# A change to a kernel

A Trainium2 kernel in raw Bass. Each change is traced through the code before it is run; then its result is given, and at the end why.

## The inputs

The reference program's inputs, by name, type and shape:

~~~text
L0_attn_X: float32 [2, 1024, 512]
L0_attn_W_in: float32 [1536, 512]
L0_attn_b_in: float32 [1536]
L0_attn_W_out: float32 [512, 512]
L0_attn_b_out: float32 [512]
L0_ffn_gate_w: float32 [512, 1536]
L0_ffn_up_w: float32 [512, 1536]
L0_ffn_down_w: float32 [1536, 512]
L0_ffn_gate_scale: float32 [1536]
L0_ffn_up_scale: float32 [1536]
L0_ffn_down_scale: float32 [512]
~~~

## The kernel

This version passes the check below. Parts that the changes do not touch are left out, as marked.

~~~python
from contextlib import ExitStack
import numpy as np
import concourse.bass as bass
from concourse import mybir
P = 128
B, S, D, I = 2, 1024, 512, 1536
KC = D // P
IB = I // P
CH = 512
NCH = B * S // CH
TPC = CH // P
NT = B * S // P
TPB = S // P
ROT = D // 2
HALF = ROT // 2
IPP = KC
NPI = IB // IPP
F32 = mybir.dt.float32
F16 = mybir.dt.float16
BF16 = mybir.dt.bfloat16
U32 = mybir.dt.uint32
ALU = mybir.AluOpType
ACT = mybir.ActivationFunctionType
AX_X = mybir.AxisListType.X
RMAX = bass.bass_isa.ReduceOp.max
RADD = bass.bass_isa.ReduceOp.add
LN_EPS = 1e-5
EXPONENT = 0x7F800000
HALF_BIT = 0x00400000
MAGIC_UP = float(2 ** 20)
MAGIC_MIN = 1.5 * 2.0 ** 14
TINY = 2.0 ** -60
F16_MAX = 65504.0
PIECES = ([("k", 0), ("v", 0)] + [(w, n) for n in range(NPI) for w in "gu"]
          + [("d", 0), ("q", 0), ("d", 1), ("d", 2), ("o", 0)])
PIECE = {key: n for n, key in enumerate(PIECES)}
QUANT = [key for key in PIECES if key[0] in "gud"]
NRAW = 3
ROUND_KV = [1, 1, 1, 1, 2, 2, 2, 2]
ROUND_GU = [2, 2, 2, 2, 2, 1, 2, 1, 2, 2, 0, 0]
def round_range(step):
    counts = ROUND_KV + ROUND_GU
    n = sum(counts[:step])
    return n, n + counts[step]
RING_A = ([("gate", 0, i) for i in range(IB)] + [("q", 0, m) for m in range(KC)] + [("asum", 0, 0)]
          + [("gate", 1, i) for i in range(IB)] + [("q", 1, m) for m in range(KC)])
KV_TILES = [[(w, c, t) for t in range(TPC) for w in "kv"] for c in range(2)]
UP_BLOCKS = [("up", 0, i) for i in range(IB)]
RING_B_REST = ([("down", 0, t) for t in range(TPC)] + [("out", 0, t) for t in range(TPC)]
               + [("up", 1, i) for i in range(IB)]
               + [("down", 1, t) for t in range(TPC)] + [("out", 1, t) for t in range(TPC)])
RING_B = [KV_TILES[0] + KV_TILES[1] + UP_BLOCKS + RING_B_REST,
          KV_TILES[0] + UP_BLOCKS + KV_TILES[1] + RING_B_REST]
PLACE_A = {key: n for n, key in enumerate(RING_A)}
PLACE_B = [{key: n for n, key in enumerate(ring)} for ring in RING_B]
NA, NB = 2, 4
def at_a(kind, j, n):
    return (j // 2) * len(RING_A) + PLACE_A[(kind, j % 2, n)]
def at_b(kind, j, n):
    return (j // 2) * len(RING_B[0]) + PLACE_B[j // 2][(kind, j % 2, n)]
def quant_at(key, k):
    return QUANT.index(key) * KC + k
def build(nc, x, w_in_t, b_qc, b_k, b_v, w_out_t, b_out, gate_w, up_w, down_w, gate_s, up_s, down_s,
          cos_f, sin_f, cos_t, sin_t, out):
    with ExitStack() as ctx:
        def sb(name, shape, dt=F32):
            return ctx.enter_context(nc.sbuf_tensor(name, shape, dt))
        def psum(name, shape, dt=F32):
            return ctx.enter_context(nc.psum_tensor(name, shape, dt))
        def sem(name):
            return ctx.enter_context(nc.semaphore(name))
        wg = sb("wg", [P, KC, I], F16)
        wu = sb("wu", [P, KC, I], F16)
        wd = sb("wd", [P, IB, D], BF16)
        wi_hi = sb("wi_hi", [P, KC, 3 * D], F16)
        wi_lo = sb("wi_lo", [P, KC, 3 * D], F16)
        wo_hi = sb("wo_hi", [P, KC, D], F16)
        wo_lo = sb("wo_lo", [P, KC, D], F16)
        raw = sb("raw", [P, NRAW, KC, D])
        gg = raw[:, 2, :, :]
        xt_hi = sb("xt_hi", [P, 2, KC, CH], F16)
        xt_lo = sb("xt_lo", [P, 2, KC, CH], F16)
        x_in = sb("x_in", [P, TPC, D])
        q32 = x_in
        xn = sb("xn", [P, 2, D])
        xn_hl = sb("xn_hl", [P, 2, 2, D], F16)
        bn6 = sb("bn6", [P, 2, 6])
        mv = sb("mv", [P, NT, 2])
        veps = sb("veps", [P, NT])
        rstd = sb("rstd", [P, NT])
        shift = sb("shift", [P, NT])
        cosf = sb("cosf", [P, S])
        sinf = sb("sinf", [P, S])
        cost = sb("cost", [P, TPB, HALF])
        sint = sb("sint", [P, TPB, HALF])
        bk_row = sb("bk_row", [P, D])
        bv_row = sb("bv_row", [P, D])
        bo_row = sb("bo_row", [P, D])
        ds_row = sb("ds_row", [P, D])
        kv_or_y = sb("kv_or_y", [P, 4, D])
        kk = kv_or_y[:, 0:2, :]
        vv = kv_or_y[:, 2, :]
        square = kv_or_y[:, 3, :]
        y_halves = kv_or_y[:, :, :].rearrange("p a e -> p (a e)").bitcast(F16)
        y_hi = y_halves[:, 0:KC * CH].rearrange("p (m t) -> p m t", m=KC)
        y_lo = y_halves[:, KC * CH:2 * KC * CH].rearrange("p (m t) -> p m t", m=KC)
        kcos = sb("kcos", [P, 2, HALF])
        ksin = sb("ksin", [P, 2, HALF])
        ksq = sb("ksq", [P, NT])
        krn = sb("krn", [P, NT])
        kv_sum = sb("kv_sum", [P, D])
        fu_hi = sb("fu_hi", [P, IB, CH], F16)
        fu_lo = sb("fu_lo", [P, IB, CH], F16)
        gate_work = sb("gate_work", [P, 4, CH])
        silu_g = gate_work[:, 0:2, :]
        fuse = gate_work[:, 2:4, :]
        qtmp = gate_work[:, 0:3, :]
        yy = sb("yy", [P, 3, D])
        magic = yy
        xf = sb("xf", [P, 2, D])
        xb = sb("xb", [P, 2, D])
        msum = xb
        ident = sb("ident", [P, P], F16)
        ones = sb("ones", [P, 1])
        mhalf = sb("mhalf", [P, 2])
        gs = sb("gs", [P, IB])
        ngs = sb("ngs", [P, IB])
        us = sb("us", [P, IB])
        nus = sb("nus", [P, IB])
        bq = sb("bq", [P, KC])
        ssq = sb("ssq", [P, 13, KC])
        ssqp = sb("ssqp", [P, 13])
        norm2 = sb("norm2", [P, 13])
        rnorm = sb("rnorm", [P, 13])
        mx = sb("mx", [P, 8])
        mr = sb("mr", [P, 8])
        room = sb("room", [P, 2])
        qmax = sb("qmax", [P, 2])
        inv = sb("inv", [P, 16])
        scl = sb("scl", [P, 16])
        asum = sb("asum", [P, 2, KC])
        asc = sb("asc", [P, 2, KC])
        ring_a = [psum(f"ring_a{n}", [P, 512]) for n in range(NA)]
        ring_b = [psum(f"ring_b{n}", [P, 512]) for n in range(NB)]
        turn = [psum(f"turn{n}", [P, 2, KC, P], F16) for n in range(2)]
        x_landed = [sem(f"x_landed{n}") for n in range(4)]
        xf_landed = [sem(f"xf_landed{n}") for n in range(2)]
        raw_landed = [sem(f"raw_landed{n}") for n in range(NRAW)]
        small_landed = sem("small_landed")
        table_t_landed = sem("table_t_landed")
        table_f_landed = sem("table_f_landed")
        out_stored = [sem(f"out_stored{n}") for n in range(3)]
        ident_zero = sem("ident_zero")
        ident_ready = sem("ident_ready")
        consts_ready = sem("consts_ready")
        stats_ready = sem("stats_ready")
        veps_ready = sem("veps_ready")
        rstd_ready = sem("rstd_ready")
        xn_ready = sem("xn_ready")
        xn_hi_ready = sem("xn_hi_ready")
        xn_lo_ready = sem("xn_lo_ready")
        turned = sem("turned")
        xt_ready = sem("xt_ready")
        a_full = sem("a_full")
        b_full = sem("b_full")
        v_ready = sem("v_ready")
        scaled_up = sem("scaled_up")
        rounded = sem("rounded")
        w_hi_ready = sem("w_hi_ready")
        w_lo_ready = sem("w_lo_ready")
        wd_ready = sem("wd_ready")
        squares_ready = sem("squares_ready")
        ssqp_ready = sem("ssqp_ready")
        rnorm_ready = sem("rnorm_ready")
        part_max = sem("part_max")
        all_max = sem("all_max")
        x_shifted = sem("x_shifted")
        scale_ready = sem("scale_ready")
        k_rotated = sem("k_rotated")
        k_ready = sem("k_ready")
        ksq_ready = sem("ksq_ready")
        krn_ready = sem("krn_ready")
        kv_ready = sem("kv_ready")
        kv_added = sem("kv_added")
        asum_ready = sem("asum_ready")
        asc_ready = sem("asc_ready")
        silu_ready = sem("silu_ready")
        fuse_ready = sem("fuse_ready")
        fu_hi_ready = sem("fu_hi_ready")
        fu_lo_ready = sem("fu_lo_ready")
        q_ready = sem("q_ready")
        q_rotated = sem("q_rotated")
        y_hi_ready = sem("y_hi_ready")
        y_lo_ready = sem("y_lo_ready")
        down_ready = sem("down_ready")
        g_ready = sem("g_ready")
        xb_ready = sem("xb_ready")
        y_ready = sem("y_ready")
        yg_ready = sem("yg_ready")
        out_ready = sem("out_ready")
        dve_done = sem("dve_done")
        pool_done = sem("pool_done")
        NORMS = [("k", [("k", 0)]), ("v", [("v", 0)])] + [(f"f{n}", [("g", n), ("u", n)]) for n in range(NPI)] \
            + [("q", [("q", 0)]), ("o", [("o", 0)])]
        ORD = {name: n for n, (name, _) in enumerate(NORMS)}
        MAXIMA = [("scales", 0, 3), ("a0", 3, 1), ("a1", 4, 1)]
        COL = {name: first for name, first, _ in MAXIMA}
        MORD = {name: n for n, (name, _, _) in enumerate(MAXIMA)}
        SC = {"k": 0, "v": 1, "f0": 2, "f1": 3, "f2": 4, "q": 5, "o": 6, "y0": 7, "y1": 8}
        NORMS_AT = {2: "f1", 6: "f2", 9: "q"}
        SUMMED = [key for _, pieces in NORMS for key in pieces]
        def raw_of(key):
            return raw[:, PIECE[key] % NRAW, :, :]
        def wait_raw(eng, key):
            eng.wait_ge(raw_landed[PIECE[key] % NRAW], 16 * (PIECE[key] // NRAW + 1))
        def raw_source(key):
            kind, n = key
            if kind in "qkv":
                c = "qkv".index(kind) * D
                return w_in_t[:, c:c + D].rearrange("(k p) e -> p k e", p=P)
            if kind == "o":
                return w_out_t.rearrange("(k p) e -> p k e", p=P)
            if kind == "d":
                return down_w[n * D:(n + 1) * D, :].rearrange("(k p) e -> p k e", p=P)
            src = gate_w if kind == "g" else up_w
            return src[:, n * D:(n + 1) * D].rearrange("(k p) i -> p k i", p=P)
        def split_of(key):
            kind = key[0]
            if kind == "o":
                return wo_hi[:, :, :], wo_lo[:, :, :], 3
            c = "qkv".index(kind) * D
            return wi_hi[:, :, c:c + D], wi_lo[:, :, c:c + D], "kvq".index(kind)
        def wait_converted(eng, key):
            if key in QUANT:
                eng.wait_ge(rounded, quant_at(key, KC - 1) + 1)
            else:
                eng.wait_ge(w_lo_ready, KC * (split_of(key)[2] + 1))
        block = ctx.enter_context(nc.Block())
        @block.sync
        def _(sp):
            def load_x(t):
                if t >= 4:
                    sp.wait_ge(xn_ready, t - 3)
                if t >= 2 * TPC and t % TPC == 0:
                    sp.wait_ge(y_hi_ready, KC * (t // TPC - 1))
                    sp.wait_ge(y_lo_ready, KC * (t // TPC - 1))
                sp.dma_start(x_in[:, t % 4, :], x[t * P:(t + 1) * P, :]).then_inc(x_landed[t % 4], 16)
            def load_piece(n):
                if n >= NRAW:
                    wait_converted(sp, PIECES[n - NRAW])
                sp.dma_start(raw[:, n % NRAW, :, :], raw_source(PIECES[n])).then_inc(raw_landed[n % NRAW], 16)
            def load_xf(t):
                if t >= 2:
                    sp.wait_ge(out_ready, t - 1)
                sp.dma_start(xf[:, t % 2, :], x[t * P:(t + 1) * P, :]).then_inc(xf_landed[t % 2], 16)
            def store(t):
                sp.wait_ge(out_ready, t + 1)
                sp.dma_start(out[t * P:(t + 1) * P, :], yy[:, t % 3, :]).then_inc(out_stored[t % 3], 16)
            for t in range(4):
                load_x(t)
            load_piece(0)
            load_piece(1)
            load_piece(2)
            for dst, src in ((gs, gate_s), (us, up_s), (bq, b_qc)):
                sp.dma_start(dst[:, :], src).then_inc(small_landed, 16)
            for row, src in ((bk_row, b_k), (bv_row, b_v), (ds_row, down_s), (bo_row, b_out)):
                sp.dma_start(row[:, :], src.rearrange("(a e) -> a e", a=1).broadcast_to([P, D]))\
                    .then_inc(small_landed, 16)
            for t in range(TPC, 2 * TPC):
                load_x(t)
            sp.dma_start(cost[:, :, :], cos_t).then_inc(table_t_landed, 16)
            sp.dma_start(sint[:, :, :], sin_t).then_inc(table_t_landed, 16)
            for n in range(3, 9):
                load_piece(n)
            sp.dma_start(cosf[:, :], cos_f).then_inc(table_f_landed, 16)
            sp.dma_start(sinf[:, :], sin_f).then_inc(table_f_landed, 16)
            for n in range(9, len(PIECES)):
                load_piece(n)
            load_xf(0)
            load_xf(1)
            for j in range(NCH):
                for t in range(j * TPC, (j + 1) * TPC):
                    if j < NCH - 2:
                        load_x(t + 2 * TPC)
                    store(t)
                    if t + 2 < NT:
                        load_xf(t + 2)
            for n in range(3):
                sp.wait_ge(out_stored[n], 16 * len(range(n, NT, 3)))
        @block.gpsimd
        def _(pool):
            own = [0]
            def done(ins):
                own[0] += 1
                ins.then_inc(pool_done, 1)
                return own[0]
            pool.memset(ident[:, :], 0.0).then_inc(ident_zero, 1)
            pool.memset(ones[:, :], 1.0).then_inc(consts_ready, 1)
            pool.memset(mhalf[:, :], -0.5).then_inc(consts_ready, 1)
            pool.wait_ge(ident_zero, 1)
            pool.affine_select(out=ident[:, :], in_=ident[:, :], compare_op=ALU.not_equal, fill=1.0, base=0,
                               pattern=[[-1, P]], channel_multiplier=1).then_inc(ident_ready, 1)
            pool.wait_ge(consts_ready, 2)
            def rsqrt_var(t):
                pool.wait_ge(stats_ready, t + 1)
                n = done(pool.tensor_scalar(veps[:, t:t + 1], mv[:, t, 1:2], LN_EPS, 1.0, ALU.add, ALU.mult))
                pool.wait_ge(pool_done, n)
                pool.tensor_tensor(rstd[:, t:t + 1], veps[:, t:t + 1], mhalf[:, 0:1], ALU.pow).then_inc(rstd_ready, 1)
            def xn_low(t):
                pool.wait_ge(xn_hi_ready, t + 1)
                pool.tensor_tensor(xn_hl[:, t % 2, 1, :], xn[:, t % 2, :], xn_hl[:, t % 2, 0, :], ALU.subtract)\
                    .then_inc(xn_lo_ready, 1)
            def shift_of(t):
                pool.wait_ge(rstd_ready, t + 1)
                done(pool.tensor_scalar(shift[:, t:t + 1], mv[:, t, 0:1], rstd[:, t:t + 1], -1.0, ALU.mult, ALU.mult))
            def norm_step(j, step):
                if step < TPC:
                    rsqrt_var(j * TPC + step)
                if 1 <= step:
                    xn_low(j * TPC + step - 1)
                    shift_of(j * TPC + step - 1)
            def norms(name):
                pieces = NORMS[ORD[name]][1]
                c, n = PIECE[pieces[0]], len(pieces)
                cols = slice(c, c + n)
                pool.wait_ge(ssqp_ready, ORD[name] + 1)
                m = done(pool.partition_all_reduce(norm2[:, cols], ssqp[:, cols], P, RADD))
                pool.wait_ge(pool_done, m)
                more = (1.25, 3.0) if n == 2 else (1.0, TINY)
                m = done(pool.tensor_scalar(norm2[:, cols], norm2[:, cols], more[0], more[1], ALU.mult, ALU.add))
                pool.wait_ge(pool_done, m)
                pool.tensor_tensor(rnorm[:, cols], norm2[:, cols], mhalf[:, 0:n], ALU.pow).then_inc(rnorm_ready, 1)
            def maximum(name):
                c, n = COL[name], MAXIMA[MORD[name]][2]
                pool.wait_ge(part_max, MORD[name] + 1)
                pool.partition_all_reduce(mr[:, c:c + n], mx[:, c:c + n], P, RMAX).then_inc(all_max, 1)
            def rotate_k(t):
                if t == 0:
                    pool.wait_ge(table_t_landed, 32)
                else:
                    pool.wait_ge(k_rotated, 2 * t)
                pool.wait_ge(k_ready, t + 1)
                k = kk[:, t % 2, 0:ROT].rearrange("p (a f) -> p a f", a=2)
                c, s = cost[:, t % TPB, :], sint[:, t % TPB, :]
                for a in range(2):
                    done(pool.tensor_tensor(kcos[:, a, :], k[:, a, :], c, ALU.mult))
                    n = done(pool.tensor_tensor(ksin[:, a, :], k[:, a, :], s, ALU.mult))
                norm_k(t)
                pool.wait_ge(pool_done, n)
                pool.tensor_tensor(k[:, 0, :], kcos[:, 0, :], ksin[:, 1, :], ALU.subtract).then_inc(k_rotated, 1)
                pool.tensor_tensor(k[:, 1, :], kcos[:, 1, :], ksin[:, 0, :], ALU.add).then_inc(k_rotated, 1)
            def norm_k(t):
                pool.wait_ge(ksq_ready, t + 1)
                n = done(pool.tensor_tensor(krn[:, t:t + 1], ksq[:, t:t + 1], mhalf[:, 0:1], ALU.pow))
                pool.wait_ge(pool_done, n)
                pool.tensor_scalar(krn[:, t:t + 1], krn[:, t:t + 1], 1e12, 0.0, ALU.min, ALU.max)\
                    .then_inc(krn_ready, 1)
            def add_kv(t):
                pool.wait_ge(kv_ready, t + 1)
                if t % TPB == 0:
                    if t:
                        pool.wait_ge(a_full, at_a("asum", 0, 0) + 1)
                    pool.tensor_copy(kv_sum[:, :], kk[:, t % 2, :]).then_inc(kv_added, 1)
                else:
                    pool.wait_ge(kv_added, t)
                    pool.tensor_tensor(kv_sum[:, :], kv_sum[:, :], kk[:, t % 2, :], ALU.add).then_inc(kv_added, 1)
            def kv(j):
                for t in range(j * TPC, (j + 1) * TPC):
                    rotate_k(t)
                    if t % TPC:
                        add_kv(t - 1)
                add_kv(t)
# ... lines 373 to 387 left out
            def rotate_q(j):
# ... lines 389 to 394 left out
                pool.wait_ge(q_ready, KC * j + 2)
                done(pool.tensor_tensor(qtmp[:, 0, :], q32[:, 0, :], c, ALU.mult))
                done(pool.tensor_tensor(qtmp[:, 1, :], q32[:, 1, :], s, ALU.mult))
                n = done(pool.tensor_tensor(qtmp[:, 2, :], q32[:, 0, :], s, ALU.mult))
                pool.wait_ge(pool_done, n)
                pool.tensor_tensor(q32[:, 0, :], qtmp[:, 0, :], qtmp[:, 1, :], ALU.subtract).then_inc(q_rotated, 1)
                pool.wait_ge(q_rotated, 2 * j + 1)
                n = done(pool.tensor_tensor(qtmp[:, 0, :], q32[:, 1, :], c, ALU.mult))
                pool.wait_ge(pool_done, n)
                pool.tensor_tensor(q32[:, 1, :], qtmp[:, 0, :], qtmp[:, 2, :], ALU.add).then_inc(q_rotated, 1)
            def residual(t):
                if t == 0:
                    pool.wait_ge(small_landed, 16 * 7)
                pool.wait_ge(x_shifted, t + 1)
                pool.tensor_tensor(xb[:, t % 2, :], xb[:, t % 2, :], bo_row[:, :], ALU.add).then_inc(xb_ready, 1)
            def finish(t):
                pool.wait_ge(yg_ready, t + 1)
                pool.tensor_tensor(yy[:, t % 3, :], yy[:, t % 3, :], xf[:, t % 2, :], ALU.add).then_inc(out_ready, 1)
            def fuse_low(j, i):
                n = IB * j + i
                pool.wait_ge(fuse_ready, n + 1)
                pool.wait_ge(fu_hi_ready, n + 1)
                pool.tensor_tensor(fu_lo[:, i, :], fuse[:, n % 2, :], fu_hi[:, i, :], ALU.subtract)\
                    .then_inc(fu_lo_ready, 1)
            for step in range(TPC + 1):
                norm_step(0, step)
            norms("k")
            norms("v")
# ... lines 423 to 425 left out
                elif j == 2:
                    kv(j)
                for i in range(IB):
                    if j == 0 and i:
                        fuse_low(j, i - 1)
                    if 1 <= j < NCH - 1 and i < TPC + 1:
                        norm_step(j + 1, i)
                    if j == 0 and i in NORMS_AT:
                        norms(NORMS_AT[i])
                if j == 0:
                    fuse_low(j, IB - 1)
                if j == 2:
                    kv(j + 1)
                rotate_q(j)
                if j == 0:
                    norms("o")
                if j % 2 == 0:
                    maximum(f"a{j // 2}")
                first = j * TPC
                residual(first)
                residual(first + 1)
                for t in range(first, first + TPC):
                    finish(t)
                    if t + 2 < first + TPC:
                        residual(t + 2)
        @block.scalar
        def _(act):
            def xn_high(t):
                act.wait_ge(xn_ready, t + 1)
                if t >= 2:
                    act.wait_ge(turned, t - 1)
                nc.scalar.activation(xn_hl[:, t % 2, 0, :], xn[:, t % 2, :], ACT.Copy).then_inc(xn_hi_ready, 1)
            def evacuate_turned(t):
                act.wait_ge(turned, t + 1)
                c = (t % TPC) * P
                nc.scalar.activation(xt_hi[:, (t // TPC) % 2, :, c:c + P], turn[t % 2][:, 0, :, :], ACT.Copy)
                nc.scalar.activation(xt_lo[:, (t // TPC) % 2, :, c:c + P], turn[t % 2][:, 1, :, :], ACT.Copy)\
                    .then_inc(xt_ready, 1)
            def sum_squares(key):
                wait_raw(act, key)
                kind, n = key
                if kind in "gu":
                    dst = (wg if kind == "g" else wu)[:, :, n * D:(n + 1) * D]
                else:
                    dst = split_of(key)[0]
                for k in range(KC):
                    nc.scalar.activation(dst[:, k, :], raw_of(key)[:, k, :], ACT.Square,
                                         accum_out=ssq[:, PIECE[key], k:k + 1]).then_inc(squares_ready, 1)
            def scale_up(n0, n1):
                for n in range(n0, n1):
                    key, k = QUANT[n // KC], n % KC
                    if k == 0:
                        if key[0] in "gu":
                            sum_squares(key)
                        wait_raw(act, key)
                    if n >= 3:
                        act.wait_ge(rounded, n - 2)
                    nc.scalar.activation(magic[:, n % 3, :], raw_of(key)[:, k, :], ACT.Copy, scale=MAGIC_UP)\
                        .then_inc(scaled_up, 1)
            def weight_high(key, col):
                hi, _, _ = split_of(key)
                act.wait_ge(scale_ready, col + 1)
                act.wait_ge(squares_ready, KC * (SUMMED.index(key) + 1))
                for k in range(KC):
                    nc.scalar.activation(hi[:, k, :], raw_of(key)[:, k, :], ACT.Copy,
                                         scale=scl[:, SC[key[0]]:SC[key[0]] + 1]).then_inc(w_hi_ready, 1)
            def scale_down(n):
                act.wait_ge(rounded, KC * (QUANT.index(("d", n)) + 1))
                nc.scalar.activation(wd[:, n * KC:(n + 1) * KC, :], wd[:, n * KC:(n + 1) * KC, :], ACT.Copy,
                                     scale=inv[:, SC[f"f{n}"]:SC[f"f{n}"] + 1]).then_inc(wd_ready, 1)
            def square_k(t):
                act.wait_ge(k_ready, t + 1)
                if t:
                    act.wait_ge(ksq_ready, t)
                nc.scalar.activation(square[:, :], kk[:, t % 2, :], ACT.Square, accum_out=ksq[:, t:t + 1])\
                    .then_inc(ksq_ready, 1)
            def silu_gate(j, i):
                n = IB * j + i
                act.wait_ge(a_full, at_a("gate", j, i) + 1)
                if n >= 2:
                    act.wait_ge(fuse_ready, n - 1)
                nc.scalar.activation(silu_g[:, n % 2, :], ring_a[at_a("gate", j, i) % NA][:, :], ACT.Silu,
                                     scale=ngs[:, i:i + 1]).then_inc(silu_ready, 1)
            def fuse_high(j, i):
                n = IB * j + i
                act.wait_ge(fuse_ready, n + 1)
                nc.scalar.activation(fu_hi[:, i, :], fuse[:, n % 2, :], ACT.Copy).then_inc(fu_hi_ready, 1)
            def gate_up(j):
                for i in range(IB):
                    silu_gate(j, i)
                    if i:
                        fuse_high(j, i - 1)
                    if j == 0:
                        if i + 1 < IB:
                            scale_up(*round_range(TPB + i + 1))
                        if i == 7:
                            sum_squares(("q", 0))
                        if i == 9:
                            scale_down(0)
                        if i == 10:
                            weight_high(("q", 0), ORD["q"])
                    elif j + 1 < NCH:
                        if 2 <= i < 2 + TPC:
                            xn_high((j + 1) * TPC + i - 2)
                        if 6 <= i < 6 + TPC:
                            evacuate_turned((j + 1) * TPC + i - 6)
                fuse_high(j, IB - 1)
            def shift_x(t):
                act.wait_ge(xf_landed[t % 2], 16 * (t // 2 + 1))
                if t >= 2:
                    act.wait_ge(y_ready, t - 1)
                nc.scalar.activation(xb[:, t % 2, :], xf[:, t % 2, :], ACT.Identity, bias=shift[:, t:t + 1],
                                     scale=rstd[:, t:t + 1]).then_inc(x_shifted, 1)
            def take_q(j):
                act.wait_ge(xn_ready, min(TPC * (j + 2), NT))
                for m in range(KC):
                    if j == 0:
                        n = round_range(TPB + IB - 1)[1] + 2 * m
                        scale_up(n, min(n + 2, len(QUANT) * KC))
                        if m == 1:
                            scale_down(1)
                    a = at_a("q", j, m)
                    act.wait_ge(a_full, a + 1)
                    nc.scalar.activation(q32[:, m, :], ring_a[a % NA][:, :], ACT.Identity, bias=bq[:, m:m + 1],
                                         scale=inv[:, SC["q"]:SC["q"] + 1]).then_inc(q_ready, 1)
            def y_high(j):
                act.wait_ge(asc_ready, j // 2 + 1)
                for m in (2, 3, 0, 1):
                    if m < 2:
                        act.wait_ge(q_rotated, 2 * j + m + 1)
                    else:
                        act.wait_ge(q_ready, KC * j + m + 1)
                    nc.scalar.activation(y_hi[:, m, :], q32[:, m, :], ACT.Copy, scale=asc[:, j // 2, m:m + 1])\
                        .then_inc(y_hi_ready, 1)
            def silu_down(j):
                for t in range(j * TPC, (j + 1) * TPC):
                    act.wait_ge(down_ready, t + 1)
                    nc.scalar.activation(gg[:, t % TPC, :], gg[:, t % TPC, :], ACT.Silu, scale=-1.0)\
                        .then_inc(g_ready, 1)
            xn_high(0)
# ... lines 566 to 577 left out
            for j in range(NCH):
# ... lines 579 to 598 left out
                if j % 2 == 0:
                    a = at_a("asum", j, 0)
                    act.wait_ge(a_full, a + 1)
                    nc.scalar.activation(asum[:, j // 2, :], ring_a[a % NA][:, 0:KC], ACT.Copy)\
                        .then_inc(asum_ready, 1)
                y_high(j)
# ... lines 605 to 610 left out
        def _(dve):
            own = [0]
            def done(ins):
                own[0] += 1
                ins.then_inc(dve_done, 1)
                return own[0]
            def then(ins):
                dve.wait_ge(dve_done, done(ins))
            def statistics(t):
                dve.wait_ge(x_landed[t % 4], 16 * (t // 4 + 1))
                then(dve.bn_stats(bn6[:, t % 2, :], x_in[:, t % 4, :]))
                dve.bn_aggr(mv[:, t, :], bn6[:, t % 2, :]).then_inc(stats_ready, 1)
            def normalise(t):
                dve.wait_ge(rstd_ready, t + 1)
                dve.wait_ge(stats_ready, t + 1)
                if t >= 2:
                    dve.wait_ge(xn_lo_ready, t - 1)
                dve.tensor_scalar(xn[:, t % 2, :], x_in[:, t % 4, :], mv[:, t, 0:1], rstd[:, t:t + 1],
                                  ALU.subtract, ALU.mult).then_inc(xn_ready, 1)
            def xn_low(t):
                dve.wait_ge(xn_hi_ready, t + 1)
                dve.wait_ge(xn_ready, t + 1)
                dve.tensor_tensor(xn_hl[:, t % 2, 1, :], xn[:, t % 2, :], xn_hl[:, t % 2, 0, :], ALU.subtract)\
                    .then_inc(xn_lo_ready, 1)
            def norm_step(j, step):
                if step < TPC:
                    statistics(j * TPC + step)
                if 1 <= step < TPC + 1:
                    normalise(j * TPC + step - 1)
            def add_squares(name):
                pieces = NORMS[ORD[name]][1]
                c, n = PIECE[pieces[0]], len(pieces)
                dve.wait_ge(squares_ready, KC * (SUMMED.index(pieces[-1]) + 1))
                dve.tensor_reduce(ssqp[:, c:c + n], ssq[:, c:c + n, :], AX_X, ALU.add).then_inc(ssqp_ready, 1)
            def power_of(ap):
                then(dve.tensor_scalar(ap.bitcast(U32), ap.bitcast(U32), EXPONENT, None, ALU.bitwise_and))
            def piece_scale(kind):
                c, r = SC[kind], rnorm[:, PIECE[(kind, 0)]:PIECE[(kind, 0)] + 1]
                dve.wait_ge(rnorm_ready, ORD[kind] + 1)
                power_of(r)
                then(dve.tensor_scalar(scl[:, c:c + 1], r, 2.0 ** 15, None, ALU.mult))
                dve.reciprocal(inv[:, c:c + 1], scl[:, c:c + 1]).then_inc(scale_ready, 1)
            def weight_low(key):
                _, lo, n = split_of(key)
                hi, _, _ = split_of(key)
                dve.wait_ge(scale_ready, ORD[key[0]] + 1)
                for k in range(KC):
                    dve.wait_ge(w_hi_ready, KC * n + k + 1)
                    dve.scalar_tensor_tensor(lo[:, k, :], raw_of(key)[:, k, :], scl[:, SC[key[0]]:SC[key[0]] + 1],
                                             hi[:, k, :], ALU.mult, ALU.subtract).then_inc(w_lo_ready, 1)
            def small_maxima():
                for c, src in enumerate((gs, us, bq)):
                    ins = dve.tensor_reduce(mx[:, c:c + 1], src[:, :], AX_X, ALU.max, apply_absolute_value=True)
                    if c < 2:
                        done(ins)
                dve.wait_ge(dve_done, own[0])
                ins.then_inc(part_max, 1)
            def ffn_room():
                dve.wait_ge(all_max, MORD["scales"] + 1)
                then(dve.tensor_tensor(room[:, 0:1], mr[:, 0:1], mr[:, 1:2], ALU.mult))
                then(dve.tensor_scalar(room[:, 0:1], room[:, 0:1], TINY, D / (F16_MAX * 0.99), ALU.max, ALU.mult))
                then(dve.reciprocal(room[:, 1:2], room[:, 0:1]))
            def ffn_scale(n):
                c, r = SC[f"f{n}"], PIECE[("g", n)]
                dve.wait_ge(rnorm_ready, ORD[f"f{n}"] + 1)
                then(dve.scalar_tensor_tensor(scl[:, c:c + 1], rnorm[:, r:r + 1], room[:, 1:2], rnorm[:, r + 1:r + 2],
                                              ALU.mult, ALU.mult))
                power_of(scl[:, c:c + 1])
                then(dve.reciprocal(inv[:, c:c + 1], scl[:, c:c + 1]))
                dve.tensor_scalar(nus[:, n * IPP:(n + 1) * IPP], us[:, n * IPP:(n + 1) * IPP],
                                  scl[:, c:c + 1], -1.0, ALU.mult, ALU.mult).then_inc(scale_ready, 1)
            def quantised(key, k):
                kind, n = key
                if kind == "d":
                    return wd[:, n * KC + k, :]
                return (wg if kind == "g" else wu)[:, k, n * D:(n + 1) * D]
            def quantise(n0, n1):
                summed = {}
                made = {}
                for step in range(n0, n1 + 2 if n1 > n0 else n0):
                    if n0 <= step - 2:
                        n = step - 2
                        key = QUANT[n // KC]
                        if key[0] in "gu":
                            dve.wait_ge(squares_ready, KC * (SUMMED.index(key) + 1))
                        dve.wait_ge(dve_done, summed[n])
                        dve.scalar_tensor_tensor(quantised(key, n % KC), magic[:, n % 3, :], MAGIC_MIN,
                                                 msum[:, n % 2, :], ALU.max, ALU.subtract).then_inc(rounded, 1)
                    if step < n1:
                        m = magic[:, step % 3, :].bitcast(U32)
                        dve.wait_ge(scaled_up, step + 1)
                        made[step] = done(dve.tensor_scalar(m, m, EXPONENT, HALF_BIT, ALU.bitwise_and,
                                                            ALU.bitwise_or))
                    if n0 <= step - 1 < n1:
                        n = step - 1
                        key = QUANT[n // KC]
                        wait_raw(dve, key)
                        dve.wait_ge(dve_done, made[n])
                        if n >= 2:
                            dve.wait_ge(rounded, n - 1)
                        summed[n] = done(dve.scalar_tensor_tensor(
                            msum[:, n % 2, :], magic[:, n % 3, :], MAGIC_MIN, raw_of(key)[:, n % KC, :],
                            ALU.max, ALU.add))
            def take_k(t):
                j = t // TPC
                n = at_b("k", j, t % TPC)
                dve.wait_ge(b_full, n + 1)
                if t >= 2:
                    dve.wait_ge(kv_added, t - 1)
                dve.scalar_tensor_tensor(kk[:, t % 2, :], ring_b[n % NB][:, :], inv[:, SC["k"]:SC["k"] + 1],
                                         bk_row[:, :], ALU.mult, ALU.add).then_inc(k_ready, 1)
            def take_v(t):
                j = t // TPC
                n = at_b("v", j, t % TPC)
                dve.wait_ge(b_full, n + 1)
                if t:
                    dve.wait_ge(kv_ready, t)
                dve.scalar_tensor_tensor(vv[:, :], ring_b[n % NB][:, :], inv[:, SC["v"]:SC["v"] + 1],
                                         bv_row[:, :], ALU.mult, ALU.add).then_inc(v_ready, 1)
            def times_v(t):
                dve.wait_ge(krn_ready, t + 1)
                dve.wait_ge(k_rotated, 2 * (t + 1))
                dve.wait_ge(v_ready, t + 1)
                dve.scalar_tensor_tensor(kk[:, t % 2, :], kk[:, t % 2, :], krn[:, t:t + 1], vv[:, :],
                                         ALU.mult, ALU.mult).then_inc(kv_ready, 1)
            def kv(j):
                for t in range(j * TPC, (j + 1) * TPC):
                    take_k(t)
                    if t % TPC:
                        times_v(t - 1)
                    take_v(t)
                times_v(t)
            def kv_first():
                for t in range(TPB):
                    take_k(t)
                    if t < TPC - 1:
                        statistics(TPC + t + 1)
                    if t < TPC:
                        normalise(TPC + t)
                    if 1 <= t < TPC + 1:
                        xn_low(TPC + t - 1)
                    quantise(*round_range(t))
                    if t == TPB - 3:
                        add_squares("f0")
                    if t:
                        times_v(t - 1)
                    take_v(t)
                times_v(t)
            def fuse_block(j, i):
                n = IB * j + i
                b = at_b("up", j, i)
                dve.wait_ge(b_full, b + 1)
                dve.wait_ge(silu_ready, n + 1)
                if n >= 2:
                    dve.wait_ge(fu_lo_ready, n - 1)
                if j == 0 and i % IPP == 0:
                    dve.wait_ge(scale_ready, ORD[f"f{i // IPP}"] + 1)
                dve.scalar_tensor_tensor(fuse[:, n % 2, :], ring_b[b % NB][:, :], nus[:, i:i + 1],
                                         silu_g[:, n % 2, :], ALU.mult, ALU.mult).then_inc(fuse_ready, 1)
            def fuse_low(j, i):
                n = IB * j + i
                dve.wait_ge(fu_hi_ready, n + 1)
                dve.tensor_tensor(fu_lo[:, i, :], fuse[:, n % 2, :], fu_hi[:, i, :], ALU.subtract)\
                    .then_inc(fu_lo_ready, 1)
# ... lines 775 to 796 left out
            def take_down(j):
                for t in range(TPC):
                    b = at_b("down", j, t)
                    dve.wait_ge(b_full, b + 1)
                    if j:
                        dve.wait_ge(out_ready, j * TPC - TPC + t + 1)
                    dve.tensor_tensor(gg[:, t, :], ring_b[b % NB][:, :], ds_row[:, :], ALU.mult)\
                        .then_inc(down_ready, 1)
            def scale_a(b):
# ... lines 806 to 809 left out
                dve.wait_ge(all_max, MORD[f"a{b}"] + 1)
                then(dve.tensor_scalar(mr[:, c:c + 1], mr[:, c:c + 1], TINY, qmax[:, 1:2], ALU.max, ALU.mult))
                then(dve.reciprocal(scl[:, y:y + 1], mr[:, c:c + 1]))
                power_of(scl[:, y:y + 1])
                dve.tensor_scalar(asc[:, b, :], asum[:, b, :], scl[:, y:y + 1], None, ALU.mult)\
                    .then_inc(asc_ready, 1)
                then(dve.reciprocal(inv[:, y:y + 1], scl[:, y:y + 1]))
                then(dve.tensor_tensor(inv[:, y:y + 1], inv[:, y:y + 1], inv[:, SC["o"]:SC["o"] + 1], ALU.mult))
            def q_bound():
                c = SC["q"]
                dve.wait_ge(scale_ready, ORD["q"] + 1)
                then(dve.tensor_scalar(qmax[:, 0:1], inv[:, c:c + 1], 32.0, TINY, ALU.mult, ALU.add))
                then(dve.scalar_tensor_tensor(qmax[:, 1:2], mr[:, 2:3], 2.0 ** -14, qmax[:, 0:1],
                                              ALU.mult, ALU.add))
            def y_low(j):
                for n, m in enumerate((2, 3, 0, 1)):
                    dve.wait_ge(y_hi_ready, KC * j + n + 1)
                    dve.scalar_tensor_tensor(y_lo[:, m, :], q32[:, m, :], asc[:, j // 2, m:m + 1], y_hi[:, m, :],
                                             ALU.mult, ALU.subtract).then_inc(y_lo_ready, 1)
            def take_out(j):
                y = SC[f"y{j // 2}"]
                for t in range(j * TPC, (j + 1) * TPC):
# ... lines 832 to 834 left out
                    if t >= 3:
                        dve.wait_ge(out_stored[t % 3], 16 * (t // 3))
                    dve.scalar_tensor_tensor(yy[:, t % 3, :], ring_b[b % NB][:, :], inv[:, y:y + 1],
                                             xb[:, t % 2, :], ALU.mult, ALU.add).then_inc(y_ready, 1)
                    dve.wait_ge(y_ready, t + 1)
                    dve.wait_ge(g_ready, t + 1)
                    dve.tensor_tensor(yy[:, t % 3, :], yy[:, t % 3, :], gg[:, t % TPC, :], ALU.mult)\
                        .then_inc(yg_ready, 1)
            for step in range(TPC + 1):
                norm_step(0, step)
            add_squares("k")
            piece_scale("k")
# ... lines 847 to 851 left out
            small_maxima()
            then(dve.tensor_scalar(ngs[:, :], gs[:, :], -1.0, None, ALU.mult))
            statistics(TPC)
            for j in range(NCH):
# ... lines 856 to 875 left out
        def _(pe):
            def fill_a(kind, j, n):
                a = at_a(kind, j, n)
                if a >= NA:
                    wait_a_free(a - NA)
                return ring_a[a % NA]
            def wait_a_free(a):
                b, n = divmod(a, len(RING_A))
                kind, jj, i = RING_A[n]
                j = 2 * b + jj
                if kind == "gate":
                    pe.wait_ge(silu_ready, IB * j + i + 1)
                elif kind == "q":
                    pe.wait_ge(q_ready, KC * j + i + 1)
                else:
                    pe.wait_ge(asum_ready, b + 1)
            def wait_b_free(b):
                batch, n = divmod(b, len(RING_B[0]))
                kind, jj, i = RING_B[batch][n]
                j = 2 * batch + jj
                if kind == "up":
                    pe.wait_ge(fuse_ready, IB * j + i + 1)
                else:
                    reader = {"k": k_ready, "v": v_ready, "down": down_ready, "out": y_ready}[kind]
                    pe.wait_ge(reader, TPC * j + i + 1)
            def fill_b(kind, j, n):
                b = at_b(kind, j, n)
                if b >= NB:
                    wait_b_free(b - NB)
                return ring_b[b % NB]
            def transposes(t):
                if t == 0:
                    pe.wait_ge(ident_ready, 1)
                pe.wait_ge(xn_lo_ready, t + 1)
                pe.wait_ge(xn_hi_ready, t + 1)
                if t >= 2:
                    pe.wait_ge(xt_ready, t - 1)
                for h in range(2):
                    for k in range(KC):
                        last = pe.transpose(turn[t % 2][:, h, k, :], xn_hl[:, t % 2, h, k * P:(k + 1) * P],
                                            ident[:, :])
                last.then_inc(turned, 1)
            def products(dst, terms):
                for n, (lhs, rhs) in enumerate(terms):
                    last = pe.matmul(dst, lhs, rhs, start=(n == 0), stop=(n == len(terms) - 1))
                return last
# ... lines 922 to 934 left out
            def gate_up(j):
                pe.wait_ge(xt_ready, TPC * (j + 1))
                for i in range(IB):
                    for kind, w, fill, full in (("g", wg, lambda: fill_a("gate", j, i), a_full),
                                                ("u", wu, lambda: fill_b("up", j, i), b_full)):
                        dst = fill()
                        if j == 0 and i % IPP == 0:
                            pe.wait_ge(rounded, quant_at((kind, i // IPP), KC - 1) + 1)
                        terms = []
                        for k in range(KC):
# ... lines 945 to 965 left out
            def sum_tokens(b):
                dst = fill_a("asum", 2 * b, 0)
                pe.wait_ge(kv_added, TPB * (b + 1))
                pe.wait_ge(consts_ready, 2)
                for m in range(KC):
                    last = pe.matmul(dst[:, m:m + 1], kv_sum[:, m * P:(m + 1) * P], ones[:, :], start=True, stop=True)
                last.then_inc(a_full, 1)
            def queries(j):
                if j == 0:
                    wait_converted(pe, ("q", 0))
                for m in range(KC):
                    dst = fill_a("q", j, m)
                    terms = []
                    for k in range(KC):
                        hi, lo = wi_hi[:, k, m * P:(m + 1) * P], wi_lo[:, k, m * P:(m + 1) * P]
                        terms += [(hi, xt_hi[:, j % 2, k, :]), (hi, xt_lo[:, j % 2, k, :]), (lo, xt_hi[:, j % 2, k, :])]
                    products(dst[:, :], terms).then_inc(a_full, 1)
# ... lines 983 to 1015 left out
def rotation_tables():
    inv_freq = (1.0 / (10000.0 ** (np.arange(0, ROT, 2, dtype=np.float64) / ROT))).astype(np.float32)
    angle = (np.arange(S, dtype=np.float32)[:, None] * inv_freq[None, :]).astype(np.float64)
    return np.cos(angle).astype(np.float32), np.sin(angle).astype(np.float32)
def kernel(L0_attn_X, L0_attn_W_in, L0_attn_b_in, L0_attn_W_out, L0_attn_b_out, L0_ffn_gate_w, L0_ffn_up_w,
# ... lines 1021 to 1048 left out
    args = [nc.dram_tensor(n, a.shape, mybir.dt.from_np(a.dtype), kind="ExternalInput").ap() for n, a in arrays.items()]
    args.append(nc.dram_tensor("out", (B * S, D), F32, kind="ExternalOutput").ap())
# ... lines 1051 to 1054 left out
~~~

## The check

Each version is built for the chip and then run in the instruction-level simulator with its race detector on. The run must end, and the outputs must be finite and agree with the reference within bounds. A version can fail by a data race, a semaphore race, a deadlock, NaN or inf, wrong values, a read of memory that it has not written, or a refusal by the build. The simulator fills memory that was never written with NaN and refuses most reads of bytes that still belong to an earlier tile. The race detector takes semaphore waits and drains, with what follows from them, as order. Queue order serves between TensorE's matmuls and transposes, except in the row-tile case below; on another engine it does not order a compute instruction's write after an earlier compute instruction's read, whatever the distance. It also counts as data races, when nothing orders them, two engines on one PSUM bank and 32-partition quadrant, reads included; two matmuls from different row tiles of one tiling mode into one bank and quadrant; and two Pool instructions in which different Q7 cores both read or both write the same 16 partitions, the cores being counted from each operand's start partition. A wait on an engine's compute instruction covers its earlier compute instructions. Most reads of SBUF or PSUM bytes last written under another tensor's name are refused, padding included.

## Change 1, to the kernel above

~~~diff
--- before.py
+++ after.py
@@ -86,7 +86,6 @@
         xn_hl = sb("xn_hl", [P, 2, 2, D], F16)
         bn6 = sb("bn6", [P, 2, 6])
         mv = sb("mv", [P, NT, 2])
-        veps = sb("veps", [P, NT])
         rstd = sb("rstd", [P, NT])
         shift = sb("shift", [P, NT])
         cosf = sb("cosf", [P, S])
@@ -154,7 +153,6 @@
         ident_ready = sem("ident_ready")
         consts_ready = sem("consts_ready")
         stats_ready = sem("stats_ready")
-        veps_ready = sem("veps_ready")
         rstd_ready = sem("rstd_ready")
         xn_ready = sem("xn_ready")
         xn_hi_ready = sem("xn_hi_ready")
@@ -303,9 +301,8 @@
             pool.wait_ge(consts_ready, 2)
             def rsqrt_var(t):
                 pool.wait_ge(stats_ready, t + 1)
-                n = done(pool.tensor_scalar(veps[:, t:t + 1], mv[:, t, 1:2], LN_EPS, 1.0, ALU.add, ALU.mult))
-                pool.wait_ge(pool_done, n)
-                pool.tensor_tensor(rstd[:, t:t + 1], veps[:, t:t + 1], mhalf[:, 0:1], ALU.pow).then_inc(rstd_ready, 1)
+                pool.tensor_scalar(rstd[:, t:t + 1], mv[:, t, 1:2], LN_EPS, -0.5, ALU.add, ALU.pow)\
+                    .then_inc(rstd_ready, 1)
             def xn_low(t):
                 pool.wait_ge(xn_hi_ready, t + 1)
                 pool.tensor_tensor(xn_hl[:, t % 2, 1, :], xn[:, t % 2, :], xn_hl[:, t % 2, 0, :], ALU.subtract)\
~~~

### Trace

1. The diff, hunk by hunk.
   - Hunk 1 drops the SBUF buffer `veps`, [P, NT] F32.
   - Hunk 2 drops the semaphore `veps_ready`.
   - Hunk 3 replaces two Pool instructions and one `pool_done` wait in `rsqrt_var` by one `tensor_scalar`. It reads `mv[:, t, 1:2]`, writes `rstd[:, t:t + 1]`, uses ALU.add with LN_EPS and ALU.pow with -0.5, and increments `rstd_ready`.

2. Does any printed line still name `veps`? Its only write and its only read were the two replaced instructions. The buffer held 16 fp32 values, 64 bytes per partition, so space does not grow. No left-out line can be checked for the name.

3. Does removing `veps_ready` leave a wait behind? No printed line waits on it or increments it. DVE's `normalise` and Pool's `shift_of` wait on `rstd_ready`, which remains.

4. Counts on `rstd_ready`: each call still makes one increment. For t=0 Pool waits `stats_ready` >= 1 and raises `rstd_ready` to 1. DVE's `normalise(0)` waits for 1. For t=7 the value becomes 8, and for t=15 it becomes 16. The printed `norm_step` calls cover tiles 0 to 3, and those for j=1 and 2 cover tiles 8 to 15. The call for tiles 4 to 7 is not visible among the printed Pool lines. The one-per-call count is the same in either case.

5. Counts on `pool_done`: `done` adds to `own[0]` and attaches an increment of one in the same call. Each `rsqrt_var` now contributes one less to both. The first printed user, `shift_of(0)`, gets 1 where it got 2 or more before. `norms("k")` then takes `m = done(...)` and waits for that m, computed from the new total. No constant target on `pool_done` is printed, so the waits remain reachable and exact.

6. Is `mv` complete at the new read? `bn_aggr(mv[:, t, :], ...)` carries `stats_ready`, and `pool.wait_ge(stats_ready, t + 1)` precedes the read. Column 1 is the variance, written under the name `mv`. That closes the input.

7. Did the removed `pool.wait_ge(pool_done, n)` order something else? It separated the write of `veps` from its read on Pool. The new form has no intermediate buffer in SBUF. It also held up the following `xn_low(t-1)` and `shift_of(t-1)`.
   - `xn_low(t-1)` has its own `xn_hi_ready` wait. Its overwrite of `xn_hl[:, t % 2, 1, :]` is protected because ACT's `xn_high` waited `turned` before raising that semaphore.
   - `shift_of(t-1)` waits `rstd_ready` >= t, which covers the Pool write it reads, and writes a column of its own.

8. ACT's `shift_x(0)` reads `shift` and `rstd` with only `xf_landed` printed before it. Is it still ordered? The Pool queue puts `shift_of(0)` ahead of `rotate_q(0)`. `y_high(0)` waits `q_rotated` >= 1, and such a wait covers Pool's earlier instructions. Where `shift_x` is called is left out. The removed wait was on Pool and gave ACT no edge of its own, so the relation is unchanged.

9. Do different Q7 cores collide? `mv` and `rstd` both start at partition 0 with 128 partitions. Core k therefore handles partitions 16k to 16k+15 for input and output, as the Trainium skill's GPSIMD engine reference describes.

10. Is `rstd` rewritten? Each t has its own column, so there is no write-after-read hazard. The `mhalf` read disappears here, while its memset and the `consts_ready` wait still serve `norms` and `norm_k`.

11. Operand legality: both tensors are fp32 in SBUF, which Pool may access, and both scalars are immediates. Pool already executes two-op `tensor_scalar` with immediates, and ALU.pow in `tensor_tensor`. Is pow accepted as the second op of a Pool `tensor_scalar`? The Trainium skill does not say. The old code's neutral `1.0, ALU.mult`, and `norm_k` splitting pow from min, could reflect a restriction or only the shape in which the code grew. No printed line closes this, so a build refusal remains possible.

12. Values: the instruction gives (var + 1e-5) raised to -0.5, with the ops in the order add then pow. For var = 1 this is about 0.999995, the same function as before. Variance is nonnegative apart from rounding and the epsilon keeps the base positive, so neither NaN nor inf follows. The old multiplication by 1.0 changed nothing. An fp32 intermediate, if it is not rounded separately, differs negligibly.

13. Weighing: no certain fault was found. The riskiest new access is the fused read of `mv` and write of `rstd`. It is closed by `pool.wait_ge(stats_ready, t + 1)` before it and by the `rstd_ready` increment on the instruction itself. The remaining risk is a refusal of pow in this instruction form. The forecast is that the version passes.

Verdict before the run: it passes the check (chance of passing: 72 in 100).

### Result

The version was refused by the build.

~~~text
AssertionError: tensor_scalar on nc.gpsimd: op0=add and op1=pow must each be one of bypass, add, subtract, mult, max, min, is_equal, is_gt, is_ge, is_le, is_lt, the Pool engine's TENSOR_SCALAR op set (neuron-cc: NCC_IXCG966 "Instruction engine check failed (Pool)"; a bit-vector op pair is a Vector-engine-only form there, NCC_IBIR766). not_equal and the bit-vector ops run on nc.vector.tensor_scalar; divide, pow, mod and abs_max on neither engine's tensor_scalar
  line 288, in build: @block.gpsimd
  line 417, in _: norm_step(0, step)
  line 315, in norm_step: rsqrt_var(j * TPC + step)
[cut]
~~~

## Why change 1 failed

Another version passed the same check. Against the failing version (the hunks that bear on the fault; 8 others are left out):

~~~diff
--- before.py
+++ after.py
@@ -86,6 +89,7 @@
         xn_hl = sb("xn_hl", [P, 2, 2, D], F16)
         bn6 = sb("bn6", [P, 2, 6])
         mv = sb("mv", [P, NT, 2])
+        veps = sb("veps", [P, NT])
         rstd = sb("rstd", [P, NT])
         shift = sb("shift", [P, NT])
         cosf = sb("cosf", [P, S])
@@ -301,8 +306,9 @@
             pool.wait_ge(consts_ready, 2)
             def rsqrt_var(t):
                 pool.wait_ge(stats_ready, t + 1)
-                pool.tensor_scalar(rstd[:, t:t + 1], mv[:, t, 1:2], LN_EPS, -0.5, ALU.add, ALU.pow)\
-                    .then_inc(rstd_ready, 1)
+                n = done(pool.tensor_scalar(veps[:, t:t + 1], mv[:, t, 1:2], LN_EPS, 1.0, ALU.add, ALU.mult))
+                pool.wait_ge(pool_done, n)
+                pool.tensor_tensor(rstd[:, t:t + 1], veps[:, t:t + 1], mhalf[:, 0:1], ALU.pow).then_inc(rstd_ready, 1)
             def xn_low(t):
                 pool.wait_ge(xn_hi_ready, t + 1)
                 pool.tensor_tensor(xn_hl[:, t % 2, 1, :], xn[:, t % 2, :], xn_hl[:, t % 2, 0, :], ALU.subtract)\
~~~

The replacement line asks Pool for `pool.tensor_scalar(rstd[:, t:t + 1], mv[:, t, 1:2], LN_EPS, -0.5, ALU.add, ALU.pow)`. The rule comes from the message: both ops of a Pool `tensor_scalar` must be in a set of eleven that holds `add` and `mult` but not `pow`. Here `op0=add` is legal and `op1=pow` is not. The message adds that `pow` runs on neither engine's `tensor_scalar`, so the Vector form would be refused too. The traceback ends in `rsqrt_var`, called from `norm_step(0, step)`. Its first trip, step 0 with t=0, already emits the instruction, so the build stops there, before any semaphore count or value matters.

In the passing version, the second hunk shown restores a `tensor_scalar` with `ALU.add, ALU.mult`, whose 1.0 multiply is neutral. It then waits on `pool_done` and issues a `tensor_tensor` with `ALU.pow` against `mhalf`. The first hunk shown restores the `veps` buffer that carries the value between the two. This cures the fault: the same function is computed with accepted instructions, and the wait orders the write of `veps` before its read.

On a chip. The build refuses this version, so no program exists and nothing reaches a chip.

The trace in hindsight. Step 13 went wrong. Step 11 asked the right question and noted that "No printed line closes this, so a build refusal remains possible", and step 13 still forecast a pass. Legality of `pow` in one instruction form was in effect inferred from its legality in `tensor_tensor`.

The printed code pointed the other way in every place. The old `rsqrt_var` filled its second op with `1.0, ALU.mult` and kept `pow` apart. `norms` ends its `tensor_scalar` with `ALU.mult, ALU.add` and then issues a `tensor_tensor` with `pow`. `norm_k` does `pow` in a `tensor_tensor` and `min`, `max` in a `tensor_scalar`. `mhalf`, a buffer filled with -0.5, exists only to supply that exponent as a tensor, which an immediate would have made needless.

Step 5 is loose on a number: before the change `shift_of(0)` got 3, since `rsqrt_var(0)` and `rsqrt_var(1)` both run ahead of it. Its conclusion stands.

To carry over. When an edit fuses ops into one Pool `tensor_scalar`, check each op against the set allowed for that instruction on that engine, since acceptance of `pow` in `tensor_tensor` proves nothing for it. A constant buffer such as `mhalf` and a neutral second op such as `1.0, ALU.mult` are signs of such a limit.
